# A change to a kernel

A Trainium2 kernel in raw Bass. Each change is traced through the code before it is run; then its result is given, and at the end why.

## The inputs

The reference program's inputs, by name, type and shape:

~~~text
x: float32 [4, 256, 128]
cond_1024: float32 [4, 128]
L0_cond_W_mod: float32 [128, 768]
L0_cond_b_mod: float32 [768]
L0_cond_W_qkv: float32 [128, 3072]
L0_cond_W_out: float32 [1024, 128]
L0_cond_b_out: float32 [128]
L0_cond_W1: float32 [128, 512]
L0_cond_b1: float32 [512]
L0_cond_W2: float32 [512, 128]
L0_cond_b2: float32 [128]
L1_cond_w_norm1: float32 [128]
L1_cond_t1_w1: float32 [128, 128]
L1_cond_t1_b1: float32 [128]
L1_cond_t1_w2: float32 [128, 256]
L1_cond_t1_b2: float32 [256]
L1_cond_w_norm2: float32 [128]
L1_cond_t2_w1: float32 [128, 128]
L1_cond_t2_b1: float32 [128]
L1_cond_t2_w2: float32 [128, 256]
L1_cond_t2_b2: float32 [256]
L1_cond_wq: float32 [128, 128]
L1_cond_bq: float32 [128]
L1_cond_wk: float32 [128, 128]
L1_cond_bk: float32 [128]
L1_cond_wv: float32 [128, 128]
L1_cond_bv: float32 [128]
L1_cond_wo: float32 [128, 128]
L1_cond_bo: float32 [128]
L1_cond_w_gate: float32 [128, 512]
L1_cond_w_up: float32 [128, 512]
L1_cond_w_down: float32 [512, 128]
L2_cond_wi: float32 [128, 128]
L2_cond_ni: float32 [128]
L2_cond_wf: float32 [128, 128]
L2_cond_nf: float32 [128]
L2_cond_wg: float32 [128, 128]
L2_cond_ng: float32 [128]
L2_cond_wo: float32 [128, 128]
L2_cond_no_: float32 [128]
L2_cond_gn: float32 [128]
L2_cond_wm1: float32 [1024, 128]
L2_cond_nm1: float32 [128]
L2_cond_wm2: float32 [128, 512]
L2_cond_nm2: float32 [512]
L2_cond_wa0: float32 [128, 128]
L2_cond_na0: float32 [128]
L2_cond_wa1: float32 [1152, 128]
L2_cond_na1: float32 [128]
L2_cond_wa2: float32 [128, 576]
L2_cond_na2: float32 [576]
L2_cond_wa3: float32 [768, 128]
L2_cond_ba3: float32 [768]
L2_cond_na3: float32 [128]
L2_cond_wr: float32 [768]
L2_cond_wa4: float32 [768, 768]
L2_cond_ba4: float32 [768]
L2_cond_na4: float32 [768]
L3_cond_norm_g: float32 [128]
L3_cond_norm_b: float32 [128]
L3_cond_Wq: float32 [128, 128]
L3_cond_bq: float32 [128]
L3_cond_Wk: float32 [128, 128]
L3_cond_bk: float32 [128]
L3_cond_Wv: float32 [128, 128]
L3_cond_bv: float32 [128]
L3_cond_emb_W: float32 [128, 256]
L3_cond_emb_b: float32 [256]
L3_cond_sn_g: float32 [128]
L3_cond_sn_b: float32 [128]
L3_cond_out_W: float32 [128, 128]
L3_cond_out_b: float32 [128]
~~~

## The kernel

This version passes the check below. Parts that the changes do not touch are left out, as marked.

~~~python
import concourse.bass as bass
import numpy as np
from concourse import mybir
from contextlib import ExitStack
F32 = mybir.dt.float32
BF16 = mybir.dt.bfloat16
F32R = mybir.dt.float32r
ALU = mybir.AluOpType
ACT = mybir.ActivationFunctionType
AX = mybir.AxisListType.X
P = 128
NB, SEQ = 4, 256
QT = SEQ // P
TT_ = NB * QT
TOK = NB * SEQ
H = 16
DH0, DH1 = 64, 8
INNER = H * DH0
FF = 512
ADA = 576
AC = 96
OUT6 = 6 * P
MAGIC = 12582912.0
def columns(sizes):
    at, n = {}, 0
    for name, size in sizes:
        at[name] = (n, n + size)
# ... lines 28 to 32 left out
W2, W2N = columns([("wa0", P), ("wa1", 2 * ADA), ("wa3", OUT6), ("wa4", 6 * OUT6), ("wi", P), ("wf", P),
                   ("wg", P), ("wo", P), ("wm1", 2 * FF), ("wm2", FF)])
W3, W3N = columns([("qkv", 3 * P), ("out", P), ("emb", 2 * P)])
COL, COLN = columns([("c", NB), ("b_mod", 6), ("b1", 4), ("t1b1", 1), ("t1b2", 2), ("t2b1", 1), ("t2b2", 2),
                     ("wn1", 1), ("wn2", 1), ("embb", 2), ("ng", 1), ("nb", 1), ("sng", 1), ("snb", 1), ("bk3", 1)])
ROW, ROWN = columns([("gates", 2 * P), ("b_out", P), ("b2", P), ("bqkv1", 3 * P), ("bo1", P), ("ni", P),
# ... lines 39 to 42 left out
QUANT = [("wa0", P * P), ("wa1", 2 * ADA * P), ("wa2", ADA * P), ("wa3", OUT6 * P), ("wa4", OUT6 * OUT6),
         ("wi", P * P), ("wf", P * P), ("wg", P * P), ("wo", P * P), ("wm1", 2 * FF * P), ("wm2", FF * P)]
QI = {name: n for n, (name, _) in enumerate(QUANT)}
TABLES = [("cos", QT * 2 * DH1), ("sin", QT * 2 * DH1), ("hmask", H), ("ident", P), ("blocks", P),
          ("sel", NB * P), ("inv_n", 11)]
def cond_seq_kernel(nc, x, w0, w1, w2, wa2, w3, col, row, adr, tab, out):
    ctx = ExitStack()
    with ctx:
        sems = {}
        def S(name):
            if name not in sems:
                sems[name] = ctx.enter_context(nc.semaphore(name))
            return sems[name]
        def sb(name, shape, dt=F32):
            return ctx.enter_context(nc.sbuf_tensor(name, shape, dt))
# ... lines 58 to 60 left out
        cols, rows = sb("cols", [P, COLN]), sb("rows", [P, ROWN])
        adrs = sb("adrs", [NB, ADRN])
        TAB, TABN = columns(TABLES)
        tabs = sb("tabs", [P, TABN])
        ident = tabs[:, slice(*TAB["ident"])]
        identb = sb("identb", [P, P], BF16)
        ones = sb("ones", [P, P])
        halves = sb("halves", [P, 8])
        def part(t, at, name, a=0, b=None):
            s, e = at[name]
            return t[:, s + a:(e if b is None else s + b)]
        xs = sb("xs", [P, TT_, P])
        xn = sb("xn", [P, TT_, P])
        tab_ = sb("tab_", [P, 2 * TT_, P])
        ta, tb = tab_[:, 0:TT_, :], tab_[:, TT_:2 * TT_, :]
        xT = sb("xT", [P, TOK])
        big = sb("big", [P, 4 * TOK])
        bns = sb("bns", [P, TT_, 6])
        mv = sb("mv", [P, TT_, 2])
        rstd = sb("rstd", [P, TT_])
# ... lines 81 to 87 left out
        def views(area, *named):
            found, n = [], 0
            for shape in named:
                size = int(np.prod(shape))
                v = area[:, n:n + size]
                if len(shape) > 1:
                    names = "abc"[:len(shape)]
                    v = v.rearrange(f"p ({' '.join(names)}) -> p {' '.join(names)}",
                                    **{k: d for k, d in zip(names, shape)})
                found.append(v)
                n += size
            return found
        nmax = sb("nmax", [P, 2, QT])
        rsum = sb("rsum", [P, 2, QT, 4])
        rrec = sb("rrec", [P, QT, 4])
# ... lines 103 to 110 stand in the diff
        qmx = xn[:, 0, :]
        km = sb("km", [P, NB])
        ks = sb("ks", [P, NB])
        AREA = 14848
        def placed(name, shape, dt=F32):
            return ctx_area.enter_context(nc.sbuf_tensor(name, shape, dt))
# ... lines 117 to 124 left out
        prob1 = tab_[:, 0:12, :].rearrange("p (s q a) d -> p s q (a d)", s=3, q=QT)
        qka = big[:, 2 * TOK:4 * TOK].rearrange("p (i t d) -> p i t d", i=2, t=QT)
        area = sb("area", [P, AREA])
        kTm, qT, vs, prob, pT, att, aT = views(
            area[:, :], (H, SEQ), (8, SEQ), (QT, INNER), (3, QT, SEQ), (2, QT, SEQ), (QT, INNER), (8, SEQ))
# ... lines 130 to 135 stand in the diff
        ctx3 = area[:, 13824:14336].rearrange("p (b d) -> p b d", b=NB)
        w2q = w0s[:, :].bitcast(BF16)[:, 0:W2N]
        wa2q = w0s[0:AC, :].bitcast(BF16)[:, W2N:W2N + 6 * P]
        bank = [ctx.enter_context(nc.psum_tensor(f"bank{i}", [P, 512], F32)) for i in range(8)]
        bankb = [b[:, :].bitcast(BF16) for b in bank]
        block = ctx.enter_context(nc.Block())
        def bview(ap, n, inner):
            return ap.unsqueeze(len(ap.shape)).to_broadcast(list(ap.shape) + [inner])
        def row_bc(r, n):
            return r.unsqueeze(1).to_broadcast([r.shape[0], n, r.shape[1]])
# ... lines 146 to 156 stand in the diff
            if name == "wa2":
                return wa2q[:, ch * P + lo:ch * P + hi]
            width = {"wa0": P, "wa1": 2 * ADA, "wa3": OUT6, "wa4": OUT6}[name]
            return part(w2q, W2, name, ch * width + lo, ch * width + hi)
        def splits(width):
# ... lines 162 to 174 left out
        def masked_key(n):
            r, g, at = 32 * (n % 4), n % H // 4, n // H * SEQ
# ... lines 177 to 201 left out
        def _(pool):
# ... lines 203 to 208 left out
                pool.tensor_tensor(t, t, halves[0:rows_, 0:n], ALU.pow).then_inc(S("rstd"), 1)
# ... lines 210 to 216 left out
            steps = [0]
            def whole_weights(name, lo=0, hi=None):
                j = QI[name]
                r = AC if name == "wa2" else P
                src = wa2s[:, :] if name == "wa2" else part(w2s, W2, name)
                dst = wa2q[:, :] if name == "wa2" else part(w2q, W2, name)
                src, dst = src[:, lo:hi], dst[:, lo:hi]
                pool.tensor_scalar(src, src, wscale[0:r, j:j + 1], MAGIC, ALU.mult, ALU.add).then_inc(S("wq_step"), 1)
                pool.wait_ge(S("wq_step"), steps[0] + 1)
                pool.tensor_scalar(src, src, MAGIC, 1.0, ALU.subtract, ALU.min).then_inc(S("wq_step"), 1)
                pool.wait_ge(S("wq_step"), steps[0] + 2)
                steps[0] += 2
                return pool.tensor_scalar(dst, src, -1.0, None, ALU.max)
            for name in ("wa0", "wa1", "wa2", "wa3"):
                whole_weights(name).then_inc(S("wq"), 1)
            for c, name in enumerate(("wa0", "wa1", "wa2", "wa3", "wr", "wa4")):
                power(name, NB, a4s[:, 2:3], 1)
                w = whole_weights("wa4", c * OUT6, (c + 1) * OUT6)
                if c == 5:
                    w.then_inc(S("wq"), 1)
# ... lines 237 to 243 stand in the diff
            def acti(o, i, f, **kw):
                return nc.scalar.activation(o, i, f, **kw)
            act.wait_ge(S("col_in"), 16)
            acti(silu_c[:, :], part(cols, COL, "c"), ACT.Silu).then_inc(S("silu_c"), 1)
            def modulated(tag, scale, bias):
                for b in range(NB):
                    act.wait_ge(S("normed_T"), 2 * TURNED.index(tag) + b // 2 + 1)
                    acti(xT[:, b * SEQ:(b + 1) * SEQ], bank[6 + b // 2][:, (b % 2) * SEQ:(b % 2 + 1) * SEQ],
                         ACT.Identity, scale=scale(b), bias=bias(b)).then_inc(S("xT"), 1)
# ... lines 253 to 263 left out
            act.sem_inc(S("a0_exp"), 2)
            with act.Fori(0, NB) as b:
                for u in range(4):
                    act.wait_ge(S("a0_qmm"), b * 4 + u + 1)
                    acti(qT[:, 2 * u:2 * u + 2, :], bank[6 + u % 2][:, :], ACT.Copy,
                         scale=float(DH0) ** -0.5).then_inc(S("a0_q"), 1)
# ... lines 270 to 290 left out
            for name, _ in QUANT:
                j = QI[name]
                r = AC if name == "wa2" else P
                src = wa2s[:, :] if name == "wa2" else part(w2s, W2, name)
# ... lines 295 to 298 left out
            for b in range(NB):
                for i, x_ in enumerate((ta, tb)):
# ... lines 301 to 303 left out
                    acti(hi_of(i), x_[:, b * QT:(b + 1) * QT, :].rearrange("p t (h d) -> p (t h) d", d=DH1)
                         .unsqueeze(2).to_broadcast([P, QT * H, 2, DH1]), ACT.Copy).then_inc(S("a1_hi"), 1)
                act.wait_ge(S("a1_qT"), b + 1)
                for c in range(2):
                    acti(qaT[:, 2 * c:2 * c + 2, b * SEQ:(b + 1) * SEQ], bank[4 * (b % 2) + c][:, :],
                         ACT.Copy).then_inc(S("a1_q"), 1)
            act.sem_inc(S("a1_exp"), 2)
            act.wait_ge(S("adr_in"), 16)
            for n in range(NH):
                core_exp(A1, n, n % 3, n % 2, (n // 4) % 2, n % 4, n // 4 if n % 4 == 0 else None)
                if n + H < NH:
                    dst, src = masked_key(n + H)
                    acti(dst, src, ACT.Copy).then_inc(S("a1_kM"), 1)
                if n == WEAVE["wa0"] - 3:
                    acti(a4[:, 0, 0:P], part(adrs, ADR, "c"), ACT.Silu).then_inc(S("silu_row"), 1)
                if n == WEAVE["wa2"] - 1:
                    act.wait_ge(S("ada_y"), 2)
                    acti(a4[:, 0, 0:ADA], a4[:, 2, 0:ADA], ACT.Silu).then_inc(S("silu_row"), 1)
# ... lines 322 to 361 stand in the diff
                acti(fT[:, half * 512:half * 512 + 512], bank[half][:, :], ACT.Identity,
                     bias=part(cols, COL, "bk3")).then_inc(S("l3_k"), 1)
            act.wait_ge(S("l3_kmax"), 1)
            for b in range(NB):
                acti(fT[:, b * SEQ:(b + 1) * SEQ], fT[:, b * SEQ:(b + 1) * SEQ], ACT.Exp, bias=km[:, b:b + 1],
                     accum_out=ks[:, b:b + 1]).then_inc(S("l3_kexp"), 1)
            act.wait_ge(S("l3_qsub"), 1)
            acti(ta[:, :, :], ta[:, :, :], ACT.Exp).then_inc(S("l3_qexp"), 1)
            for half in range(2):
                act.wait_ge(S("l3_kT"), half + 1)
                acti(tb[:, 4 * half:4 * half + 4, :], two(half), ACT.Copy).then_inc(S("l3_kt"), 1)
            for half in range(2):
                act.wait_ge(S("l3_qT"), half + 1)
                acti(xT[:, half * 512:half * 512 + 512], bank[4 + half][:, :], ACT.Copy).then_inc(S("l3_q"), 1)
            for half in range(2):
                act.wait_ge(S("l3_y"), half + 1)
                acti(ta[:, 4 * half:4 * half + 4, :], two(half), ACT.Copy).then_inc(S("l3_ys"), 1)
            for b in range(NB):
                act.wait_ge(S("normed_T"), 2 * TURNED.index("n3y") + b // 2 + 1)
                acti(xT[:, b * SEQ:(b + 1) * SEQ], bank[6 + b // 2][:, (b % 2) * SEQ:(b % 2 + 1) * SEQ],
                     ACT.Silu, scale=emb3[:, 0, b:b + 1], bias=emb3[:, 1, b:b + 1]).then_inc(S("xT"), 1)
        @block.tensor
        def _(pe):
            mm = nc.tensor.matmul
# ... lines 386 to 399 left out
            def transposes(done, src=xn, banks=(6, 7)):
                for t in range(TT_):
                    m = nc.tensor.transpose(bank[banks[t // 4]][:, (t % 4) * P:(t % 4 + 1) * P], src[:, t, :], ident)
                    if t % 4 == 3:
                        m.then_inc(S(done), 1)
# ... lines 405 to 566 left out
            def ada_product(name, pieces):
                n, r, width = ADA_SHAPE[name]
# ... lines 569 to 587 left out
            for i in range(NH + 3):
                if i < NH:
                    g, at = i % H // 4, i // H * SEQ
# ... lines 591 to 604 left out
                    m.then_inc(S("a1_aTmm"), 1)
            for t in range(TT_):
                pe.wait_ge(S("a1_aT"), t // 4 + 1)
                m = mm(bank[t // 4][:, (t % 4) * P:(t % 4 + 1) * P], xT[:, t * P:(t + 1) * P], part(w1s, W1, "wo"),
# ... lines 609 to 616 stand in the diff
                    pe.wait_ge(S("xT"), 3 * NB + 2 * half + 2)
                if u == 6:
                    pe.wait_ge(S("xT"), 4 * NB)
                if u >= 8:
                    pe.wait_ge(S("m1_u"), (u - 8) // 2 + 1)
                m = mm(bank[u % 8][:, :], part(w1s, W1, "up" if up else "gate", j * P, (j + 1) * P),
# ... lines 623 to 690 stand in the diff
                pe.wait_ge(S("xT"), 4 * NB + 2 * half + 2)
                mm(bank[half][:, :], part(w3s, W3, "qkv", 2 * P, 3 * P), xT[:, half * 512:half * 512 + 512],
                   start=True, stop=True).then_inc(S("l3_kmm"), 1)
            for t in range(TT_):
                mm(bank[2 + t // 2][:, (t % 2) * 2 * P:(t % 2 + 1) * 2 * P], xT[:, t * P:(t + 1) * P],
# ... lines 696 to 726 left out
        def _(dve):
            V = nc.vector
            chain = [0]
            def link(ins):
                chain[0] = chain[0] + 1
                ins.then_inc(S("dve_step"), 1)
                dve.wait_ge(S("dve_step"), chain[0])
            def tt(o, a, b, op=ALU.mult):
                return V.tensor_tensor(o, a, b, op)
            def ts(o, a, s1, s2, op0, op1=ALU.bypass):
                return V.tensor_scalar(o, a, s1, s2, op0, op1) if s2 is not None else V.tensor_scalar(o, a, s1, None, op0)
            def by_tile(v):
                return v.unsqueeze(2).to_broadcast([P, v.shape[1], P])
            def layer_norm(tag, src, eps):
                for t in range(TT_):
                    m = V.bn_stats(bns[:, t, :], src[:, t, :])
                link(m)
                for t in range(TT_):
                    m = V.bn_aggr(mv[:, t, :], bns[:, t, :])
                link(m)
                ts(rstd[:, :], mv[:, :, 1], eps, None, ALU.add).then_inc(S("variance"), 1)
                dve.wait_ge(S("rstd"), POWERS.index(tag) + 1)
                for t in range(TT_):
                    m = ts(xn[:, t, :], src[:, t, :], mv[:, t, 0:1], rstd[:, t:t + 1], ALU.subtract, ALU.mult)
                m.then_inc(S("normed"), 1)
                dve.wait_ge(S("normed"), NORMS.index(tag) + 1)
            def rms(tag, src, scratch, width, eps):
                link(tt(scratch, src, src))
# ... lines 755 to 771 stand in the diff
            dve.wait_ge(S("x_in"), 16)
            layer_norm("n0a", xs, 1e-5)
            dve.wait_ge(S("tab_in"), 16)
            V.tensor_copy(identb[:, :], ident).then_inc(S("identb"), 1)
# ... lines 776 to 778 left out
            ts(mod0[:, 1:5:3, :], mod0[:, 1:5:3, :], 1.0, None, ALU.add).then_inc(S("mod0"), 1)
# ... lines 780 to 809 left out
            with dve.Fori(0, NB) as b:
                V.tensor_copy(xTb[:, :], xT[:, bass.ds(b * SEQ, SEQ)]).then_inc(S("a0_xTb"), 1)
                for u in range(4):
                    dve.wait_ge(S("a0_kmm"), b * 4 + u + 1)
                    src = bank[6 + u % 2][:, :].rearrange("p (c k) -> p c k", c=2)
# ... lines 815 to 871 left out
            turned = big[:, TT_ * 2 * P:TT_ * 4 * P].rearrange("p (i t d) -> p i t d", i=2, t=TT_)
# ... lines 873 to 905 left out
            for n in range(H):
                dst, src = masked_key(n)
# ... lines 908 to 944 left out
            def weave(i):
                for name in ADA_NAMES:
                    s = i - WEAVE[name]
                    n, r, width = ADA_SHAPE[name]
# ... lines 949 to 990 left out
            for u in range(8):
                dve.wait_ge(S("m1_mm"), 2 * u + 2)
                dve.wait_ge(S("m1_g"), u + 1)
                j, half = u % 4, u // 4
                o = big[:, j * TOK + half * 512:j * TOK + half * 512 + 512]
                tt(o, o, bank[(2 * u + 1) % 8][:, :]).then_inc(S("m1_u"), 1)
# ... lines 997 to 1093 stand in the diff
                src = bank[2 + t // 2][:, (t % 2) * 2 * P:(t % 2 + 1) * 2 * P]
                tt(ta[:, t, :], src[:, 0:P], part(rows, ROW, "bqv3", 0, P), ALU.add)
                m = tt(big[:, t * P:(t + 1) * P], src[:, P:2 * P], part(rows, ROW, "bqv3", P, 2 * P), ALU.add)
            m.then_inc(S("l3_v"), 1)
            dve.wait_ge(S("l3_k"), 2)
# ... lines 1099 to 1103 left out
            tt(qh, qh, qmx[:, :].unsqueeze(2).to_broadcast([P, TT_ * H, DH1]), ALU.subtract).then_inc(S("l3_qsub"), 1)
# ... lines 1105 to 1107 left out
            tt(qh, qh, qmx[:, :].unsqueeze(2).to_broadcast([P, TT_ * H, DH1])).then_inc(S("l3_qsoft"), 1)
# ... lines 1109 to 1124 left out
def shape_tables():
    at, n = columns(TABLES)
# ... lines 1127 to 1133 left out
    scale = np.float32(DH1) ** np.float32(-0.5)
# ... lines 1135 to 1148 left out
def kernel(**inputs):
# ... lines 1150 to 1160 left out
    wa2 = L(2, "wa2").T.reshape(6, AC, P).transpose(1, 0, 2).reshape(AC, -1)
# ... lines 1162 to 1169 left out
    rows = np.concatenate([bm[2 * P:3 * P], bm[5 * P:], L(0, "b_out"), L(0, "b2"), L(1, "bq"), L(1, "bk"),
# ... lines 1171 to 1183 left out
~~~

## The check

Each version is built for the chip and then run in the instruction-level simulator with its race detector on. The run must end, and the outputs must be finite and agree with the reference within bounds. A version can fail by a data race, a semaphore race, a deadlock, NaN or inf, wrong values, a read of memory that it has not written, or a refusal by the build. The simulator fills memory that was never written with NaN and refuses most reads of bytes that still belong to an earlier tile.

## Change 1, to the kernel above

~~~diff
--- before.py
+++ after.py
@@ -103,8 +103,6 @@
         wsum = sb("wsum", [P, len(QUANT)])
         wclip = sb("wclip", [P, len(QUANT)])
         wscale = sb("wscale", [P, len(QUANT)])
-        am = sb("am", [P, 4, TT_])
-        asc = sb("asc", [P, 4, TT_])
         a4s = sb("a4s", [NB, 8])
         a4q = sb("a4q", [NB, OUT6], BF16)
         a4T = sb("a4T", [P, 6, NB], BF16)
@@ -130,6 +128,12 @@
         par, fT, fTm = views(area[:, :], (NB, OUT6), (TOK,), (TT_, P))
         areab = area[:, :].bitcast(BF16)
         qi, qiT, hq, hqT = views(areab[:, 2 * 9728:], (3, TT_, P), (3, TOK), (QT, FF), (2, 4, P))
+        u3, = views(area[:, 5120:], (2, 3 * 4 * P))
+        u3 = u3.rearrange("p h (j t d) -> p h j t d", j=3, t=4)
+        hidn, = views(area[:, 5120:], (TT_, FF))
+        junk, = views(areab[:, 2 * 9216:], (2, FF))
+        dev2, sq, top2, am2, qs = views(area[:, 14336:], (7, TT_), (7, TT_), (2, 12), (2, 12), (2, 12))
+        top2, am2, qs = (v.rearrange("p h (j t) -> p h j t", j=3) for v in (top2, am2, qs))
         xTb, yb = tb[:, 0:QT, :].rearrange("p a b -> p (a b)"), tb[:, 4:4 + QT, :]
         a4 = big[0:NB, 0:3 * 2 * ADA].rearrange("p (a n) -> p a n", a=3)
         params = adrs[:, 0:OUT6]
@@ -146,11 +150,19 @@
         def two(i, w=512):
             return bank[i][:, :].rearrange("p (t d) -> p t d", d=P)
         ADA_NAMES = ["wa0", "wa1", "wa2", "wa3", "wa4"]
-        POWERS = ["n0a", "n0b", "n1a", "wa0", "wa1", "wa2", "wa3", "wr", "wa4", "n1b", "n2a", "r2a", "o2", "r2o",
-                  "n2b", "r2b", "r2h", "n3", "n3y"]
-        NORMS = ["n0a", "n0b", "n1a", "n1b", "n2a", "n2b", "n3", "n3y"]
+        POWERS = ["n0a", "n0b", "n1a", "wa0", "wa1", "wa2", "wa3", "wr", "wa4", "n1b", "n3", "n3y"]
+        NORMS = ["n0a", "n0b", "n1a", "n1b", "n3", "n3y"]
         TURNED = ["n0a", "n0b", "n1a", "n1b", "n3", "n3y"]
-        QUANTS = ["h2_q", "h2_q", "h2_q", "o2q", "m2q"]
+        DEVIATIONS = {"n2a": (1e-6, P), "h2": (1e-8, P), "oo": (1e-5, P), "o2": (1e-8, P), "n2b": (1e-6, P),
+                      "m2": (1e-8, P), "hh": (1e-8, FF)}
+        SQUARED = [tag for tag in DEVIATIONS if tag[0:2] != "n2"]
+        WHOLE = [("wi", 0), ("wg", 0), ("wf", 0), ("wf", 1), ("wi", 1), ("wg", 1), ("wo", 0), ("wo", 1),
+                 ("wm1", 0), ("wm1", 1)]
+        PLACE = {"wi": 0, "wf": 1, "wg": 2, "wo": 0, "wm1": 0}
+        def half_of(half):
+            return range(4 * half, 4 * half + 4)
+        def nth(tags, tag, half):
+            return 2 * list(tags).index(tag) + half + 1
         ADA_SHAPE = {"wa0": (1, P, P), "wa1": (1, P, 2 * ADA), "wa2": (6, AC, P), "wa3": (1, P, OUT6),
                      "wa4": (6, P, OUT6)}
         def ada_weight(name, ch, lo, hi):
@@ -237,7 +249,25 @@
             for name in ("wi", "wf", "wg", "wo", "wm1", "wm2"):
                 whole_weights(name).then_inc(S("wq"), 1)
             power("n1b", P, rstd[:, :], TT_)
-            for tag in ("n2a", "r2a", "o2", "r2o", "n2b", "r2b", "r2h", "n3", "n3y"):
+            for n, (tag, (eps, width)) in enumerate(DEVIATIONS.items()):
+                for half in range(2):
+                    r = dev2[:, n, 4 * half:4 * half + 4]
+                    if tag in SQUARED:
+                        pool.wait_ge(S("l2_square"), nth(SQUARED, tag, half))
+                        pool.tensor_scalar(r, sq[:, n, 4 * half:4 * half + 4], 1.0 / width, eps, ALU.mult,
+                                           ALU.add).then_inc(S("l2_variance"), 1)
+                    else:
+                        pool.wait_ge(S("l2_stats"), nth(("n2a", "n2b"), tag, half))
+                        pool.tensor_scalar(r, mv[:, 4 * half:4 * half + 4, 1], eps, None, ALU.add
+                                           ).then_inc(S("l2_variance"), 1)
+                    pool.wait_ge(S("l2_variance"), 2 * n + half + 1)
+                    pool.tensor_tensor(r, r, halves[:, 0:4], ALU.pow).then_inc(S("l2_rstd"), 1)
+                    if tag == "m2":
+                        for t in half_of(half):
+                            pool.wait_ge(S("m2_h"), t + 1)
+                            pool.tensor_tensor(hidn[:, t, :], big[:, t * FF:(t + 1) * FF], part(rows, ROW, "nm2"),
+                                               ALU.mult).then_inc(S("m2_hn"), 1)
+            for tag in ("n3", "n3y"):
                 power(tag, P, rstd[:, :], TT_)
         @block.scalar
         def _(act):
@@ -322,40 +352,96 @@
             for half in range(2):
                 act.wait_ge(S("a1_aTmm"), half + 1)
                 acti(xT[:, half * 512:half * 512 + 512], bank[6 + half][:, :], ACT.Copy).then_inc(S("a1_aT"), 1)
+            for b in range(NB):
+                act.wait_ge(S("par_mm"), b + 1)
+                for s in range(2):
+                    m = acti(par[:, b, s * 384:(s + 1) * 384], bank[2 + 2 * (b % 2) + s][:, 0:384], ACT.Copy)
+                m.then_inc(S("par"), 1)
             modulated("n1b", lambda b: ada1[:, 2, b:b + 1], lambda b: ada1[:, 3, b:b + 1])
             for u in range(8):
                 act.wait_ge(S("m1_mm"), 2 * u + 1)
                 j, half = u % 4, u // 4
                 acti(big[:, j * TOK + half * 512:j * TOK + half * 512 + 512], bank[(2 * u) % 8][:, :],
                      ACT.Gelu).then_inc(S("m1_g"), 1)
-            def quantised_T(tag, js):
-                for j in js:
-                    act.wait_ge(S("whole_T"), QUANTS.index(tag) + j + 1)
-                    acti(qiT[:, j, :], bankb[j], ACT.Copy).then_inc(S("whole_Ts"), 1)
-            quantised_T("h2_q", range(3))
-            act.wait_ge(S("h2_pre"), 1)
-            acti(tb[:, :, :], tb[:, :, :], ACT.Silu).then_inc(S("h2_silu_i"), 1)
-            act.wait_ge(S("h2_pre"), 3)
-            acti(fTm[:, :, :], fTm[:, :, :], ACT.Silu).then_inc(S("h2_silu_g"), 1)
-            acti(ta[:, :, :], ta[:, :, :], ACT.Sigmoid).then_inc(S("h2_sig"), 1)
+            def squares(tag, half, src):
+                n, count = list(DEVIATIONS).index(tag), nth(SQUARED, tag, half)
+                if count > 2:
+                    act.wait_ge(S("l2_square"), count - 2)
+                for t in half_of(half):
+                    m = acti(junk[:, half, (t % 4) * P:(t % 4 + 1) * P], src(t), ACT.Square,
+                             accum_out=sq[:, n, t:t + 1])
+                m.then_inc(S("l2_square"), 1)
+            def turned(k):
+                name, half = WHOLE[k]
+                act.wait_ge(S("whole_T"), k + 1)
+                acti(qiT[:, PLACE[name], half * 512:half * 512 + 512], bankb[6 + k % 2][:, 0:512],
+                     ACT.Copy).then_inc(S("whole_Ts"), 1)
+            def product(n, dst, f):
+                name, half = WHOLE[n]
+                act.wait_ge(S("h2_mm"), n + 1)
+                for t in half_of(half):
+                    m = acti(dst[:, t, :], two(n)[:, t % 4, :], f, scale=am2[:, half, PLACE[name], t % 4:t % 4 + 1])
+                m.then_inc(S("h2_act"), 1)
+            for half in range(2):
+                act.wait_ge(S("l2_ready"), half + 1)
+                squares("h2", half, lambda t: xn[:, t, :])
+            for k in range(6):
+                name, half = WHOLE[k]
+                if k % 3 == 0:
+                    act.wait_ge(S("l2_scale"), half + 1)
+                for t in range(4):
+                    o = u3[:, half, PLACE[name], t, :]
+                    m = acti(o, o, ACT.Copy, scale=qs[:, half, PLACE[name], t:t + 1])
+                m.then_inc(S("h2_scaled"), 1)
+            for k in range(3):
+                turned(k)
+            product(0, tb, ACT.Silu)
+            product(1, fTm, ACT.Silu)
+            for k in range(3, 6):
+                turned(k)
+            product(2, ta, ACT.Sigmoid)
+            product(3, ta, ACT.Sigmoid)
             for half in range(2):
                 act.wait_ge(S("h2_fT"), half + 1)
-                acti(fT[:, half * 512:half * 512 + 512], bank[half][:, :], ACT.Copy).then_inc(S("h2_fTs"), 1)
+                acti(fT[:, half * 512:half * 512 + 512], bank[2 + half][:, :], ACT.Copy).then_inc(S("h2_fTs"), 1)
+            product(4, tb, ACT.Silu)
+            product(5, fTm, ACT.Silu)
             for half in range(2):
                 act.wait_ge(S("h2_oT"), half + 1)
-                acti(xn[:, 4 * half:4 * half + 4, :], two(4 + half), ACT.Copy).then_inc(S("h2_o"), 1)
-            quantised_T("o2q", [0])
-            quantised_T("m2q", [0])
-            act.wait_ge(S("m2_am"), 1)
-            for t in range(TT_):
-                act.wait_ge(S("m2_mm"), t + 1)
-                acti(big[:, t * FF:(t + 1) * FF], bank[2 * (t % 2) + 2][:, :], ACT.Silu,
-                     scale=am[:, 0, t:t + 1]).then_inc(S("m2_silu"), 1)
-            for t in range(TT_):
-                act.wait_ge(S("m2_hq"), t + 1)
-                acti(hq[:, t % 2, :], big[:, t * FF:(t + 1) * FF], ACT.Copy).then_inc(S("m2_hqs"), 1)
+                squares("oo", half, lambda t: two(6 + half)[:, t % 4, :])
+            for half in range(2):
+                act.wait_ge(S("l2_ready"), 3 + half)
+                squares("o2", half, lambda t: xn[:, t, :])
+            for k in (6, 7):
+                turned(k)
+            for half in range(2):
+                act.wait_ge(S("l2_ready"), 5 + half)
+                squares("m2", half, lambda t: xn[:, t, :])
+            for k in (8, 9):
+                turned(k)
+            def hidden_squares(t):
+                act.wait_ge(S("m2_h"), t + 1)
+                if t >= 2:
+                    act.wait_ge(S("m2_square"), t - 1)
+                m = acti(junk[:, t % 2, :], big[:, t * FF:(t + 1) * FF], ACT.Square,
+                         accum_out=sq[:, 6, t:t + 1])
+                m.then_inc(S("m2_square"), 1)
+                if t % 4 == 3:
+                    act.wait_ge(S("m2_square"), t + 1)
+                    act.sem_inc(S("l2_square"), 1)
+            def hidden_turned(t):
                 act.wait_ge(S("m2_hqT"), t + 1)
                 acti(hqT[:, t % 2, :, :], bankb[t % 2][:, 0:512], ACT.Copy).then_inc(S("m2_hqTs"), 1)
+            act.wait_ge(S("l2_square"), 2 * len(SQUARED) - 2)
+            for t in range(TT_ + 1):
+                if t < TT_:
+                    act.wait_ge(S("m2_mm"), t + 1)
+                    acti(big[:, t * FF:(t + 1) * FF], bank[2 * (t % 2) + 2][:, :], ACT.Silu,
+                         scale=am2[:, t // 4, 0, t % 4:t % 4 + 1]).then_inc(S("m2_silu"), 1)
+                if t >= 1:
+                    hidden_squares(t - 1)
+            for t in range(TT_):
+                hidden_turned(t)
             modulated("n3", lambda b: part(cols, COL, "ng"), lambda b: part(cols, COL, "nb"))
             for half in range(2):
                 act.wait_ge(S("l3_kmm"), half + 1)
@@ -609,8 +695,17 @@
                        start=True, stop=True)
                 if t % 4 == 3:
                     m.then_inc(S("a1_ymm"), 1)
+            pe.wait_ge(S("par_rows"), 1)
+            for b in range(NB):
+                if b >= 2:
+                    pe.wait_ge(S("par"), b - 1)
+                for s in range(2):
+                    m = mm(bank[2 + 2 * (b % 2) + s][:, 0:384], part(tabs, TAB, "sel", b * P, (b + 1) * P)[0:NB, :],
+                           params[:, s * 384:(s + 1) * 384], start=True, stop=True)
+                m.then_inc(S("par_mm"), 1)
             pe.wait_ge(S("normed"), NORMS.index("n1b") + 1)
             transposes("normed_T")
+            pe.wait_ge(S("par"), NB)
             for u in range(16):
                 half, j, up = u // 8, (u % 8) // 2, u % 2
                 if u in (0, 8):
@@ -623,68 +718,72 @@
                        xT[:, half * 512:half * 512 + 512], start=True, stop=True)
                 m.then_inc(S("m1_mm"), 1)
             down("m1_ymm", w1s, W1, "down", lambda half: pe.wait_ge(S("m1_u"), 8))
-            pe.wait_ge(S("par_rows"), 1)
-            for b in range(NB):
-                for s in range(2):
-                    m = mm(bank[2 + 2 * (b % 2) + s][:, 0:384], part(tabs, TAB, "sel", b * P, (b + 1) * P)[0:NB, :],
-                           params[:, s * 384:(s + 1) * 384], start=True, stop=True)
-                m.then_inc(S("par_mm"), 1)
-                if b == 1:
-                    pe.wait_ge(S("par"), 2)
-            def quantised_T(tag, js):
-                for j in js:
-                    pe.wait_ge(S("whole"), QUANTS.index(tag) + j + 1)
-                    for t in range(TT_):
-                        m = nc.tensor.transpose(bankb[j][:, t * P:(t + 1) * P], qi[:, j, t, :], identb[:, :])
-                    m.then_inc(S("whole_T"), 1)
-            pe.wait_ge(S("par"), 4)
-            quantised_T("h2_q", range(3))
-            for n, name in enumerate(("wi", "wf", "wg")):
-                pe.wait_ge(S("whole_Ts"), n + 1)
-                pe.wait_ge(S("wq"), QI[name] + 1)
-                for t in range(TT_):
-                    m = mm(two((3, 5, 0)[n] + t // 4)[:, t % 4, :], qiT[:, n, t * P:(t + 1) * P],
-                           part(w2q, W2, name), start=True, stop=True)
+            def turn_whole(k):
+                name, half = WHOLE[k]
+                pe.wait_ge(S("whole"), k + 1)
+                if k >= 2:
+                    pe.wait_ge(S("whole_Ts"), k - 1)
+                for t in half_of(half):
+                    m = nc.tensor.transpose(bankb[6 + k % 2][:, (t % 4) * P:(t % 4 + 1) * P],
+                                            qi[:, PLACE[name], t, :], identb[:, :])
+                m.then_inc(S("whole_T"), 1)
+            def whole_product(k, to):
+                name, half = WHOLE[k]
+                pe.wait_ge(S("whole_Ts"), k + 1)
+                for t in half_of(half):
+                    m = mm(two(to)[:, t % 4, :], qiT[:, PLACE[name], t * P:(t + 1) * P], part(w2q, W2, name),
+                           start=True, stop=True)
                 m.then_inc(S("h2_mm"), 1)
-            pe.wait_ge(S("h2_sig"), 1)
-            pe.wait_ge(S("h2_pre"), 3)
-            transposes("h2_fT", ta, (0, 1))
-            pe.wait_ge(S("h2_i"), 1)
-            transposes("h2_iT", tb, (2, 3))
-            pe.wait_ge(S("h2_scan"), NB)
-            for t in range(TT_):
-                m = nc.tensor.transpose(two(4 + t // 4)[:, t % 4, :], xT[:, t * P:(t + 1) * P], ident)
-                if t % 4 == 3:
-                    m.then_inc(S("h2_oT"), 1)
-            quantised_T("o2q", [0])
-            pe.wait_ge(S("whole_Ts"), 4)
-            for t in range(TT_):
-                m = mm(two(1 + t // 4)[:, t % 4, :], qiT[:, 0, t * P:(t + 1) * P], part(w2q, W2, "wo"),
-                       start=True, stop=True)
-            m.then_inc(S("o2_mm"), 1)
-            quantised_T("m2q", [0])
-            pe.wait_ge(S("whole_Ts"), 5)
             pe.wait_ge(S("wq"), len(QUANT))
-            for t in range(TT_):
+            for k in range(7):
+                if k < 6:
+                    turn_whole(k)
+                if k >= 1:
+                    whole_product(k - 1, k - 1)
+            def half_T(done, src, half, to):
+                for t in half_of(half):
+                    m = nc.tensor.transpose(two(to)[:, t % 4, :], src(t), ident)
+                m.then_inc(S(done), 1)
+            for half in range(2):
+                pe.wait_ge(S("h2_act"), 3 + half)
+                half_T("h2_fT", lambda t: ta[:, t, :], half, 2 + half)
+            for half in range(2):
+                pe.wait_ge(S("h2_i"), half + 1)
+                half_T("h2_iT", lambda t: tb[:, t, :], half, half)
+                pe.wait_ge(S("h2_scan"), 2 * half + 2)
+                half_T("h2_oT", lambda t: xT[:, t * P:(t + 1) * P], half, 6 + half)
+            for k in (6, 7):
+                turn_whole(k)
+                whole_product(k, k - 6)
+            def hidden_product(t):
+                if t % 4 == 0:
+                    pe.wait_ge(S("whole_Ts"), 9 + t // 4)
                 if t >= 2:
                     pe.wait_ge(S("m2_h"), t - 1)
                 for s in range(2):
                     m = mm(bank[2 * (t % 2) + 2 + s][:, :], qiT[:, 0, t * P:(t + 1) * P],
                            part(w2q, W2, "wm1", s * FF, (s + 1) * FF), start=True, stop=True)
                 m.then_inc(S("m2_mm"), 1)
+            turn_whole(8)
+            turn_whole(9)
             for t in range(TT_):
-                pe.wait_ge(S("m2_hqs"), t + 1)
-                if t >= 2:
-                    pe.wait_ge(S("m2_hqTs"), t - 1)
-                for c in range(4):
-                    m = nc.tensor.transpose(bankb[t % 2][:, c * P:(c + 1) * P], hq[:, t % 2, c * P:(c + 1) * P],
-                                            identb[:, :])
-                m.then_inc(S("m2_hqT"), 1)
-                pe.wait_ge(S("m2_hqTs"), t + 1)
-                for c in range(4):
-                    m = mm(two(6 + t // 4)[:, t % 4, :], hqT[:, t % 2, c, :], part(w2q, W2, "wm2", c * P, (c + 1) * P),
-                           start=(c == 0), stop=(c == 3))
-                m.then_inc(S("m2_ymm"), 1)
+                hidden_product(t)
+            for t in range(TT_ + 1):
+                if t < TT_:
+                    pe.wait_ge(S("m2_hq"), t + 1)
+                    if t >= 2:
+                        pe.wait_ge(S("m2_hqTs"), t - 1)
+                    for c in range(4):
+                        m = nc.tensor.transpose(bankb[t % 2][:, c * P:(c + 1) * P], hq[:, t % 2, c * P:(c + 1) * P],
+                                                identb[:, :])
+                    m.then_inc(S("m2_hqT"), 1)
+                if t >= 1:
+                    r = t - 1
+                    pe.wait_ge(S("m2_hqTs"), r + 1)
+                    for c in range(4):
+                        m = mm(two(6 + r // 4)[:, r % 4, :], hqT[:, r % 2, c, :], part(w2q, W2, "wm2", c * P, (c + 1) * P),
+                               start=(c == 0), stop=(c == 3))
+                    m.then_inc(S("m2_ymm"), 1)
             pe.wait_ge(S("normed"), NORMS.index("n3") + 1)
             transposes("normed_T")
             for half in range(2):
@@ -755,17 +854,6 @@
                 link(V.tensor_reduce(rstd[:, :], scratch, AX, ALU.add))
                 ts(rstd[:, :], rstd[:, :], 1.0 / width, eps, ALU.mult, ALU.add).then_inc(S("variance"), 1)
                 dve.wait_ge(S("rstd"), POWERS.index(tag) + 1)
-            def quantise(src, j, dst, weight):
-                n = src.shape[2]
-                link(V.tensor_reduce(am[:, j, :], src, AX, ALU.max, apply_absolute_value=True))
-                link(ts(am[:, j, :], am[:, j, :], 1e-5, None, ALU.max))
-                link(V.reciprocal(asc[:, j, :], am[:, j, :]))
-                link(ts(asc[:, j, :], asc[:, j, :], 127.0, None, ALU.mult))
-                link(tt(src, src, asc[:, j, :].unsqueeze(2).to_broadcast([P, TT_, n])))
-                link(ts(src, src, MAGIC, MAGIC, ALU.add, ALU.subtract))
-                ts(dst, src, 127.0, -128.0, ALU.min, ALU.max).then_inc(S("whole"), 1)
-                link(ts(am[:, j, :], am[:, j, :], 1.0 / 127.0, wclip[:, QI[weight]:QI[weight] + 1],
-                        ALU.mult, ALU.mult))
             V.memset(wsum[:, :], 0.0).then_inc(S("wsum_zero"), 1)
             dve.wait_ge(S("silu_c"), 1)
             V.tensor_copy(silu_rep[:, :, :], silu_c[:, :].unsqueeze(2).to_broadcast([P, NB, P])).then_inc(S("silu_rep"), 1)
@@ -997,97 +1085,157 @@
             for half in range(2):
                 dve.wait_ge(S("m1_ymm"), half + 1)
                 link(tt(xs[:, 4 * half:4 * half + 4, :], xs[:, 4 * half:4 * half + 4, :], two(half), ALU.add))
-            for b in range(NB):
-                dve.wait_ge(S("par_mm"), b + 1)
-                for s in range(2):
-                    m = V.tensor_copy(par[:, b, s * 384:(s + 1) * 384], bank[2 + 2 * (b % 2) + s][:, 0:384])
-                m.then_inc(S("par"), 1)
-            dve.wait_ge(S("par"), NB)
             def batched(t):
                 return t.rearrange("p (b q) d -> p b q d", q=QT)
-            def par_bc(j):
-                return par[:, :, j * P:(j + 1) * P].unsqueeze(2).to_broadcast([P, NB, QT, P])
-            layer_norm("n2a", xs, 1e-6)
-            link(tt(batched(xn[:, :, :]), batched(xn[:, :, :]), par_bc(1)))
-            link(tt(batched(xn[:, :, :]), batched(xn[:, :, :]), par_bc(0), ALU.add))
-            rms("r2a", xn[:, :, :], ta[:, :, :], P, 1e-8)
-            link(tt(xn[:, :, :], xn[:, :, :], by_tile(rstd[:, :])))
-            for j, (nw, w) in enumerate((("ni", "wi"), ("nf", "wf"), ("ng", "wg"))):
-                link(tt(ta[:, :, :], xn[:, :, :], row_bc(part(rows, ROW, nw), TT_)))
-                quantise(ta[:, :, :], j, qi[:, j, :, :], w)
-            for j, dst in enumerate((tb, ta, fTm)):
-                dve.wait_ge(S("h2_mm"), j + 1)
-                for half in range(2):
-                    m = tt(dst[:, 4 * half:4 * half + 4, :], two((3, 5, 0)[j] + half),
-                           by_tile(am[:, j, 4 * half:4 * half + 4]))
-                m.then_inc(S("h2_pre"), 1)
-            dve.wait_ge(S("h2_silu_i"), 1)
-            dve.wait_ge(S("h2_sig"), 1)
-            V.scalar_tensor_tensor(tb[:, :, :], ta[:, :, :], 1.0, tb[:, :, :], ALU.subtract, ALU.mult,
-                                   reverse0=True).then_inc(S("h2_i"), 1)
-            dve.wait_ge(S("h2_fTs"), 2)
-            for b in range(NB):
-                dve.wait_ge(S("h2_iT"), b // 2 + 1)
-                V.tensor_tensor_scan(xT[:, b * SEQ:(b + 1) * SEQ], fT[:, b * SEQ:(b + 1) * SEQ],
-                                     bank[2 + b // 2][:, (b % 2) * SEQ:(b % 2 + 1) * SEQ], 0.0,
-                                     ALU.mult, ALU.add).then_inc(S("h2_scan"), 1)
-            dve.wait_ge(S("h2_o"), 2)
-            rms("o2", xn[:, :, :], ta[:, :, :], P, 1e-5)
-            link(tt(xn[:, :, :], xn[:, :, :], by_tile(rstd[:, :])))
-            link(tt(xn[:, :, :], xn[:, :, :], row_bc(part(rows, ROW, "gn"), TT_)))
-            dve.wait_ge(S("h2_silu_g"), 1)
-            link(tt(xn[:, :, :], xn[:, :, :], fTm[:, :, :]))
-            rms("r2o", xn[:, :, :], ta[:, :, :], P, 1e-8)
-            link(tt(xn[:, :, :], xn[:, :, :], by_tile(rstd[:, :])))
-            link(tt(xn[:, :, :], xn[:, :, :], row_bc(part(rows, ROW, "no"), TT_)))
-            quantise(xn[:, :, :], 0, qi[:, 0, :, :], "wo")
-            dve.wait_ge(S("o2_mm"), 1)
-            for half in range(2):
-                m = tt(ta[:, 4 * half:4 * half + 4, :], two(1 + half), by_tile(am[:, 0, 4 * half:4 * half + 4]))
-            link(m)
-            link(tt(batched(ta[:, :, :]), batched(ta[:, :, :]), par_bc(2)))
-            link(tt(xs[:, :, :], xs[:, :, :], ta[:, :, :], ALU.add))
-            layer_norm("n2b", xs, 1e-6)
-            link(tt(batched(xn[:, :, :]), batched(xn[:, :, :]), par_bc(4)))
-            link(tt(batched(xn[:, :, :]), batched(xn[:, :, :]), par_bc(3), ALU.add))
-            rms("r2b", xn[:, :, :], ta[:, :, :], P, 1e-8)
-            link(tt(xn[:, :, :], xn[:, :, :], by_tile(rstd[:, :])))
-            link(tt(xn[:, :, :], xn[:, :, :], row_bc(part(rows, ROW, "nm1"), TT_)))
-            quantise(xn[:, :, :], 0, qi[:, 0, :, :], "wm1")
-            dve.sem_inc(S("m2_am"), 1)
-            for t in range(TT_):
-                dve.wait_ge(S("m2_silu"), t + 1)
-                hid = big[:, t * FF:(t + 1) * FF]
-                V.scalar_tensor_tensor(hid, bank[2 * (t % 2) + 3][:, :], am[:, 0, t:t + 1], hid, ALU.mult,
-                                       ALU.mult).then_inc(S("m2_h"), 1)
-            dve.wait_ge(S("m2_h"), TT_)
-            hid = big[:, :].rearrange("p (t d) -> p t d", d=FF)
-            for t in range(TT_):
-                m = tt(xT[:, (t % 2) * FF:(t % 2 + 1) * FF], hid[:, t, :], hid[:, t, :])
-                link(m)
-                m = V.tensor_reduce(rstd[:, t:t + 1], xT[:, (t % 2) * FF:(t % 2 + 1) * FF], AX, ALU.add)
-            link(m)
-            ts(rstd[:, :], rstd[:, :], 1.0 / FF, 1e-8, ALU.mult, ALU.add).then_inc(S("variance"), 1)
-            dve.wait_ge(S("rstd"), POWERS.index("r2h") + 1)
-            for t in range(TT_):
-                m = V.scalar_tensor_tensor(hid[:, t, :], hid[:, t, :], rstd[:, t:t + 1], part(rows, ROW, "nm2"),
-                                           ALU.mult, ALU.mult)
-            link(m)
-            link(V.tensor_reduce(am[:, 1, :], hid, AX, ALU.max, apply_absolute_value=True))
-            link(ts(am[:, 1, :], am[:, 1, :], 1e-5, None, ALU.max))
-            link(V.reciprocal(asc[:, 1, :], am[:, 1, :]))
-            link(ts(asc[:, 1, :], asc[:, 1, :], 127.0, None, ALU.mult))
-            link(ts(am[:, 1, :], am[:, 1, :], 1.0 / 127.0, wclip[:, QI["wm2"]:QI["wm2"] + 1], ALU.mult, ALU.mult))
-            for t in range(TT_):
-                link(ts(hid[:, t, :], hid[:, t, :], asc[:, 1, t:t + 1], MAGIC, ALU.mult, ALU.add))
-                link(ts(hid[:, t, :], hid[:, t, :], MAGIC, 127.0, ALU.subtract, ALU.min))
-                ts(hid[:, t, :], hid[:, t, :], -128.0, None, ALU.max).then_inc(S("m2_hq"), 1)
-            dve.wait_ge(S("m2_ymm"), TT_)
-            for half in range(2):
-                m = tt(ta[:, 4 * half:4 * half + 4, :], two(6 + half), by_tile(am[:, 1, 4 * half:4 * half + 4]))
-            link(m)
-            link(tt(batched(ta[:, :, :]), batched(ta[:, :, :]), par_bc(5)))
-            link(tt(xs[:, :, :], xs[:, :, :], ta[:, :, :], ALU.add))
+            def mark(ins):
+                chain[0] += 1
+                ins.then_inc(S("dve_step"), 1)
+                return chain[0]
+            def after(step):
+                dve.wait_ge(S("dve_step"), step)
+            def dev(tag, t=None):
+                n = list(DEVIATIONS).index(tag)
+                return dev2[:, n, t:t + 1]
+            def wait_dev(tag, half):
+                dve.wait_ge(S("l2_rstd"), nth(DEVIATIONS, tag, half))
+            def stats(half):
+                for t in half_of(half):
+                    m = V.bn_stats(bns[:, t, :], xs[:, t, :])
+                after(mark(m))
+                for t in half_of(half):
+                    m = V.bn_aggr(mv[:, t, :], bns[:, t, :])
+                m.then_inc(S("l2_stats"), 1)
+            def par_of(t, j):
+                return par[:, t // QT, j * P:(j + 1) * P]
+            def centred(tag, half, j):
+                dve.wait_ge(S("l2_stats"), nth(("n2a", "n2b"), tag, half))
+                for t in half_of(half):
+                    m = V.scalar_tensor_tensor(xn[:, t, :], xs[:, t, :], mv[:, t, 0:1], par_of(t, j), ALU.subtract, ALU.mult)
+                return mark(m)
+            def shifted(tag, half, j, step):
+                wait_dev(tag, half)
+                after(step)
+                for t in half_of(half):
+                    m = V.scalar_tensor_tensor(xn[:, t, :], xn[:, t, :], dev(tag, t), par_of(t, j), ALU.mult, ALU.add)
+                m.then_inc(S("l2_ready"), 1)
+            def largest(ready, half, names, norms):
+                dve.wait_ge(S("l2_ready"), ready)
+                for name, nw in zip(names, norms):
+                    m = tt(u3[:, half, PLACE[name]], xn[:, 4 * half:4 * half + 4, :], row_bc(part(rows, ROW, nw), 4))
+                after(mark(m))
+                n = len(names)
+                return mark(V.tensor_reduce(top2[:, half, 0:n, :].rearrange("p j t -> p (j t)"),
+                                            u3[:, half, 0:n].rearrange("p j t d -> p (j t) d"), AX, ALU.max,
+                                            apply_absolute_value=True))
+            def worths(tag, half, at, n, weight, step):
+                wait_dev(tag, half)
+                after(step)
+                r = dev2[:, list(DEVIATIONS).index(tag), 4 * half:4 * half + 4].unsqueeze(1).to_broadcast([P, n, 4])
+                a, q = am2[:, half, at:at + n, :], qs[:, half, at:at + n, :]
+                link(tt(a, top2[:, half, at:at + n, :], r))
+                link(ts(a, a, 1e-5, None, ALU.max))
+                link(V.reciprocal(q, a))
+                link(V.scalar_tensor_tensor(q, q, 127.0, r, ALU.mult, ALU.mult))
+                V.scalar_tensor_tensor(a, a, 1.0 / 127.0, wclip[:, QI[weight]:QI[weight] + n].unsqueeze(2)
+                                       .to_broadcast([P, n, 4]), ALU.mult, ALU.mult).then_inc(S("l2_scale"), 1)
+            def rounded(k):
+                name, half = WHOLE[k]
+                o = u3[:, half, PLACE[name]]
+                after(mark(ts(o, o, 127.0, -128.0, ALU.min, ALU.max)))
+                ts(qi[:, PLACE[name], 4 * half:4 * half + 4, :], o, MAGIC, MAGIC, ALU.add, ALU.subtract
+                   ).then_inc(S("whole"), 1)
+            def residual(half, src, at, j, ready, n):
+                dve.wait_ge(S(ready), n)
+                for t in half_of(half):
+                    m = V.scalar_tensor_tensor(ta[:, t, :], src[:, t % 4, :], am2[:, half, at, t % 4:t % 4 + 1],
+                                               par_of(t, j), ALU.mult, ALU.mult)
+                after(mark(m))
+                h4 = slice(4 * half, 4 * half + 4)
+                return mark(tt(xs[:, h4, :], xs[:, h4, :], ta[:, h4, :], ALU.add))
+            dve.wait_ge(S("par"), NB)
+            for half in range(2):
+                stats(half)
+            steps = [centred("n2a", half, 1) for half in range(2)]
+            for half in range(2):
+                shifted("n2a", half, 0, steps[half])
+            steps = [largest(1 + half, half, ("wi", "wf", "wg"), ("ni", "nf", "ng")) for half in range(2)]
+            for half in range(2):
+                worths("h2", half, 0, 3, "wi", steps[half])
+            for k in range(6):
+                dve.wait_ge(S("h2_scaled"), k + 1)
+                rounded(k)
+            def gated(half):
+                dve.wait_ge(S("h2_act"), (2, 6)[half])
+                h4 = slice(4 * half, 4 * half + 4)
+                return mark(tt(fTm[:, h4, :], fTm[:, h4, :], row_bc(part(rows, ROW, "gn"), 4)))
+            gates_ = [gated(0)]
+            for half in range(2):
+                dve.wait_ge(S("h2_act"), (4, 5)[half])
+                h4 = slice(4 * half, 4 * half + 4)
+                V.scalar_tensor_tensor(tb[:, h4, :], ta[:, h4, :], 1.0, tb[:, h4, :], ALU.subtract, ALU.mult,
+                                       reverse0=True).then_inc(S("h2_i"), 1)
+                dve.wait_ge(S("h2_fTs"), half + 1)
+                dve.wait_ge(S("h2_iT"), half + 1)
+                for b in (2 * half, 2 * half + 1):
+                    V.tensor_tensor_scan(xT[:, b * SEQ:(b + 1) * SEQ], fT[:, b * SEQ:(b + 1) * SEQ],
+                                         bank[half][:, (b % 2) * SEQ:(b % 2 + 1) * SEQ], 0.0,
+                                         ALU.mult, ALU.add).then_inc(S("h2_scan"), 1)
+            gates_.append(gated(1))
+            steps = []
+            for half in range(2):
+                wait_dev("oo", half)
+                after(gates_[half])
+                for t in half_of(half):
+                    m = V.scalar_tensor_tensor(xn[:, t, :], two(6 + half)[:, t % 4, :], dev("oo", t), fTm[:, t, :],
+                                               ALU.mult, ALU.mult)
+                m.then_inc(S("l2_ready"), 1)
+                steps.append(largest(3 + half, half, ("wo",), ("no",)))
+            def spread(half, n):
+                dve.wait_ge(S("l2_scale"), n)
+                o = u3[:, half, 0]
+                after(mark(tt(o, o, by_tile(qs[:, half, 0, :]))))
+            for half in range(2):
+                worths("o2", half, 0, 1, "wo", steps[half])
+                spread(half, 3 + half)
+                rounded(6 + half)
+            steps = []
+            for half in range(2):
+                after(residual(half, two(half), 0, 2, "h2_mm", 7 + half))
+                stats(half)
+                steps.append(centred("n2b", half, 4))
+            for half in range(2):
+                shifted("n2b", half, 3, steps[half])
+            steps = [largest(5 + half, half, ("wm1",), ("nm1",)) for half in range(2)]
+            for half in range(2):
+                worths("m2", half, 0, 1, "wm1", steps[half])
+                spread(half, 5 + half)
+                rounded(8 + half)
+            dve.wait_ge(S("l2_scale"), 6)
+            for t in range(TT_ + 2):
+                if t < TT_:
+                    dve.wait_ge(S("m2_silu"), t + 1)
+                    hid = big[:, t * FF:(t + 1) * FF]
+                    V.scalar_tensor_tensor(hid, bank[2 * (t % 2) + 3][:, :], am2[:, t // 4, 0, t % 4:t % 4 + 1], hid,
+                                           ALU.mult, ALU.mult).then_inc(S("m2_h"), 1)
+                if t >= 2:
+                    r = t - 2
+                    dve.wait_ge(S("m2_hn"), r + 1)
+                    m = V.tensor_reduce(top2[:, r // 4, 1, r % 4:r % 4 + 1], hidn[:, r, :], AX, ALU.max,
+                                        apply_absolute_value=True)
+            last = mark(m)
+            for half in range(2):
+                worths("hh", half, 1, 1, "wm2", last)
+                dve.wait_ge(S("l2_scale"), 7 + half)
+                for t in half_of(half):
+                    o = hidn[:, t, :]
+                    after(mark(ts(o, o, qs[:, half, 1, t % 4:t % 4 + 1], 127.0, ALU.mult, ALU.min)))
+                    after(mark(ts(o, o, -128.0, MAGIC, ALU.max, ALU.add)))
+                    if t >= 2:
+                        dve.wait_ge(S("m2_hqT"), t - 1)
+                    ts(hq[:, t % 2, :], o, MAGIC, None, ALU.subtract).then_inc(S("m2_hq"), 1)
+            for half in range(2):
+                m = residual(half, two(6 + half), 1, 5, "m2_ymm", 4 * half + 4)
+            after(m)
             layer_norm("n3", xs, 1e-5)
             for t in range(TT_):
                 dve.wait_ge(S("l3_qv"), t // 2 * 2 + 2)
~~~

### Trace

**Step 1. Hunks in order.**
- `am` and `asc` are removed.
- New views on `area`: `u3`, `hidn`, `junk`, and `dev2, sq, top2, am2, qs` from 14336.
- `POWERS`, `NORMS` shortened; `QUANTS` removed; `DEVIATIONS`, `SQUARED`, `WHOLE`, `PLACE`, `half_of`, `nth` added.
- Pool: the `power` loop shrinks to n3 and n3y. A loop over `DEVIATIONS` × halves uses `l2_square`, `l2_stats`, `l2_variance`, `l2_rstd`, `m2_h`, `m2_hn`.
- ACT: copies of `par` move here from DVE; new `squares`, `turned`, `product`, hidden stages.
- PE: `par_mm` moves before n1b; transposes and products run by halves on banks 0 to 7.
- DVE: `quantise` removed; the layer-2 body is rewritten by halves (`stats`, `centred`, `shifted`, `largest`, `worths`, `rounded`, `spread`, `residual`).

**Step 2. Do the views overlap?** In fp32 columns: `par` 0–3072, `fT` –4096, `fTm` –5120. `u3` has 2·1536 = 3072 columns, to 8192. `hidn` has 8·512 = 4096, 5120–9216. `junk` is 1024 bf16 = 512 columns, 9216–9728. `qi` –11264, `qiT` –12800, `hq` –13312, `hqT` –13824, `ctx3` –14336. The small ones take 56+56+24+24+24 = 184, to 14520, under `AREA = 14848`. Only `hidn` and `u3` share bytes. Pool writes `hidn` after `m2_h`, hence after `m2_mm`; PE issues `hidden_product(0)` after `turn_whole(9)`, which waits for `whole` at 10, the final use of `u3`. These views do not collide.

**Step 3. Does the moved `par` transfer stall?** PE: `if b >= 2: pe.wait_ge(S("par"), b - 1)`; trip b=2 needs 1, b=3 needs 2. ACT increments `par` once per b after `par_mm` b+1. Banks are 2,3 / 4,5 / 2,3 / 4,5. `pe.wait_ge(S("par"), NB)` stands before m1 reuses the banks. The increment of `par_rows` and the earlier users of banks 2–5 and of columns 0–3072 lie in omitted lines. No cycle shows in what is printed.

**Step 4. First half of layer 2.** DVE `stats(0)`, `stats(1)` give `l2_stats` 1, 2. Pool for n2a waits for `nth(...)` = 1, then 2, and raises `l2_variance` and `l2_rstd` to 1, 2. `shifted` waits for `l2_rstd` 1, 2 and raises `l2_ready` to 1, 2. ACT `squares("h2", ...)` raises `l2_square` to 1, 2; Pool h2 gives `l2_rstd` 3, 4; `worths("h2", ...)` waits for 3, 4 and gives `l2_scale` 1, 2. ACT scaling waits for 1 at k=0 and 2 at k=3. All advance.

Arithmetic: `top2*r` is the normalised maximum, `q = 127*r/a` scales the unnormalised `u3`, and `a/127*wclip` is the factor back. Clamping before rounding at integer bounds gives the same integers. `PLACE` wi, wf, wg matches the order in `QI`. This stage carries the old formula.

**Step 5. Products and banks.** PE issues turn 0, then turn 1 with product 0 to bank 0, and finally product 5 to bank 5. `turn_whole(k)` waits for `whole_Ts` k−1, which frees bank 6+k%2. `h2_fT` half 0 writes bank 2 after `h2_act` 3, the read by `product(2)`; half 1 writes bank 3 after 4. `h2_iT` writes bank 0 or 1, read by products 0 and 1 earlier. `h2_oT` writes banks 6, 7 after `turned(5)`, since `whole_product(5, 5)` waited for `whole_Ts` 6. No two engines meet in a bank here.

ACT waits for `h2_fT` only after `product(3)`, which is what PE needs. DVE half 1 needs `h2_act` 5, from `product(4)`, which follows `h2_fT` 2. That is satisfiable.

**Step 6. oo, o2, n2b.** `l2_square` 3, 4 (oo) lead to `l2_rstd` 5, 6; DVE writes `xn` and gives `l2_ready` 3, 4; `l2_square` 5, 6 lead to `l2_rstd` 7, 8 and `l2_scale` 3, 4. `turn_whole(6)`, `(7)` and products to banks 0, 1 give `h2_mm` 7, 8, awaited by `residual`. Then `stats` gives `l2_stats` 3, 4; Pool n2b gives `l2_rstd` 9, 10; `shifted` gives `l2_ready` 5, 6. Progress continues so far.

**Step 7. The m2 entry on Pool, half 0.** ACT `squares("m2", 0, ...)` raises `l2_square` to 7. Pool runs n=5, half=0, raises `l2_variance` to 11, then `l2_rstd` to 11. Still inside `for half in range(2)` comes:

`if tag == "m2": for t in half_of(half): pool.wait_ge(S("m2_h"), t + 1)`

With half=0, t=0, Pool stops until `m2_h` reaches 1. Only after `m2_h` reaches 4 does it go on to half=1, whose `tensor_tensor(... ALU.pow).then_inc(S("l2_rstd"), 1)` is the twelfth increment. Can `m2_h` rise before that twelfth?

**Step 8. Who raises `m2_h`?** The sole printed increment is DVE's `V.scalar_tensor_tensor(hid, ...).then_inc(S("m2_h"), 1)` in `for t in range(TT_ + 2)`. That loop stands after

`for half in range(2): worths("m2", half, 0, 1, "wm1", steps[half]); spread(half, 5 + half); rounded(8 + half)`.

At half=0, `wait_dev("m2", 0)` needs 2·5+0+1 = 11: met. DVE goes through `spread`, `rounded(8)`. At half=1, `wait_dev("m2", 1)` needs `l2_rstd` >= 2·5+1+1 = 12. So DVE waits for 12 with `m2_h` at 0, while Pool holds 12 back until `m2_h` is 4. Each stream executes its waits in program order, and the Trainium skill says the GpSimd and VectorE queues are strict FIFO, so neither can pass its wait.

**Step 9. Could another path break the cycle?** Nothing but this Pool loop increments `l2_rstd`. The other engines stop too: PE's `turn_whole(9)` needs `whole` 10, from `rounded(9)`, which DVE never reaches; ACT waits in `turned(9)`; `m2_mm` stays at 0. `squares("m2", 1)` has raised `l2_square` to 8, but Pool has not come to that wait. The cycle holds on every schedule and does not depend on timing.

**Step 10. Remaining places, briefly.** `l2_square` 9, 10 come from `act.sem_inc` after `m2_square` waits, behind a wait for 8; all increments are ACT's. `junk` reuse is guarded by `count - 2` and by `m2_square`. `hq` slot reuse waits for `m2_hqT` t−1. Each `scalar_tensor_tensor` that reads a bank takes one PSUM tensor. In the new loop Pool touches only SBUF: `mv`, `sq`, `dev2`, `halves`, `big`, `hidn`, `rows`. No earlier refusal or race shows.

**Step 11. Forecast.** The certain fault is the Pool–DVE cycle: Pool waits for `m2_h` 1 before giving `l2_rstd` 12, and DVE waits for `l2_rstd` 12 before giving `m2_h` 1. The traced steps before it advance without a fault, apart from the omitted lines of step 3. The run is expected to stop there with Pool, DVE, ACT and PE all waiting: a deadlock.

Verdict before the run: it deadlocks (chance of passing: 2 in 100).

### Result

The version deadlocked.

~~~text
DeadlockException: Deadlock detected!
simulate(): machine quiescent with 18 timeline(s) still parked — deadlock:
  core 0 I-224: parked on SemWait { wait: SyncWait { sync_type: semaphore, id: 126, ant_name: Some("m2_h"), wait_mode: sem_ge_imm, wait_value: Some(1), wait_reg: None }, receive_overhead_ns: 35 }
  core 0 I-2947: parked on SemWait { wait: SyncWait { sync_type: semaphore, id: 226, ant_name: Some("whole"), wait_mode: sem_ge_imm, wait_value: Some(10), wait_reg: None }, receive_overhead_ns: 12 }
  core 0 I-4445: parked on SemWait { wait: SyncWait { sync_type: semaphore, id: 124, ant_name: Some("l2_rstd"), wait_mode: sem_ge_imm, wait_value: Some(12), wait_reg: None }, receive_overhead_ns: 11 }
[cut]
~~~

## Trying a fix

Steps 7 to 9 found this: I-224 is Pool's wait for `m2_h` 1, I-4445 DVE's for `l2_rstd` 12, I-2947 PE's for `whole` 10; the message is cut after these. Pool must give both m2 deviations before its `hidn` products.

~~~diff
--- before.py
+++ after.py
@@ -263,9 +263,9 @@
                     pool.wait_ge(S("l2_variance"), 2 * n + half + 1)
                     pool.tensor_tensor(r, r, halves[:, 0:4], ALU.pow).then_inc(S("l2_rstd"), 1)
-                    if tag == "m2":
-                        for t in half_of(half):
-                            pool.wait_ge(S("m2_h"), t + 1)
-                            pool.tensor_tensor(hidn[:, t, :], big[:, t * FF:(t + 1) * FF], part(rows, ROW, "nm2"),
-                                               ALU.mult).then_inc(S("m2_hn"), 1)
+                if tag == "m2":
+                    for t in range(TT_):
+                        pool.wait_ge(S("m2_h"), t + 1)
+                        pool.tensor_tensor(hidn[:, t, :], big[:, t * FF:(t + 1) * FF], part(rows, ROW, "nm2"),
+                                           ALU.mult).then_inc(S("m2_hn"), 1)
             for tag in ("n3", "n3y"):
                 power(tag, P, rstd[:, :], TT_)
~~~

`l2_rstd` reaches 12 before Pool first waits for `m2_h`, so DVE gives `whole` 10 and the hidden stages start. Pool still makes eight products in tile order, `m2_hn` still ends at 8, and the hh entries follow as before. No count or space changes. What remains is a second fault in the tail, which the first run never reached: a race over a shared area, or wrong values. The printed waits there look complete. Chance of passing: 80 in 100.

The patched version passed the check.

The run confirms that the tail behind the old stop passes the check; the patched version was not run on a chip. The patch cures the fault. It gives up no usable overlap: DVE's `m2_h` loop already stands behind both halves. Delaying half 1 on DVE and PE instead would not do by itself: `hidn` tile 3 covers columns 6656 to 7168, where `u3` holds half 1. No other printed place shows the slip.

## Why change 1 failed

The rule: of two engines, at least one must be able to pass its wait without the other's later increment. It follows from the printed order of waits and from the premise of step 8. Before the change Pool had no wait for `m2_h`: DVE itself multiplied by `nm2`, and each deviation was one entry for all tiles. A chip would hang too, since the Trainium skill, under debugging hangs, names an unsatisfiable set of semaphore waits as a cause (not run).

The trace in hindsight. The forecast of the deadlock was right. Steps 7 and 8 decided it, and step 9 rightly ruled out another way for the twelfth `l2_rstd`. Step 3 left the increment of `par_rows` and the earlier users of the banks to omitted lines; the first run went past that point without a stall, and the patched version passed with those lines unchanged. Step 10 looked ahead at the hidden stages and found no fault there, and the run of the patched version agrees. ACT parked in `turned(9)` fits the code, but no printed line of the message shows it.

To carry over. When a wait for a later stage is added to one engine's stream, as here inside a per-half loop, check that the stage can start without any increment that this engine gives only after the wait.
